# A change to a kernel

A Trainium2 kernel in raw Bass. Each change is traced through the code before it is run; then its result is given, and at the end why.

## The inputs

From the reference program:

~~~python
kernel_name = 'mk_gnn_ffn_d2_gnn_r32_d45c2d'
~~~

The reference program's inputs, by name, type and shape:

~~~text
x: float32 [256, 512]
src: int32 [4352]
dst: int32 [4352]
edge_type_32: int32 [4352]
edge_weight1: float32 [4352, 1]
L0_gnn_weight: float32 [512, 512]
L0_gnn_bias: float32 [512]
L0_ffn_gate_w: float32 [64, 512]
L0_ffn_gate_b: float32 [64]
L0_ffn_w1: float32 [64, 512, 256]
L0_ffn_w3: float32 [64, 512, 256]
L0_ffn_w2: float32 [64, 256, 512]
L1_gnn_bases: float32 [8, 512, 512]
L1_gnn_w_comp: float32 [32, 8]
L1_gnn_h_bias: float32 [512]
L1_ffn_W: float32 [8, 512, 512]
~~~

## The kernel

This version passes the check below. Parts that the changes do not touch are left out, as marked.

~~~python
import concourse.bass as bass
from concourse import mybir
from contextlib import ExitStack
def build(nc, x, src, dst, etype, ew, w0, bias0, gate_w, gate_b, w1, w3, w2, bases, w_comp, bias1, wf, out):
    fp32, bf16, i32, u32 = mybir.dt.float32, mybir.dt.bfloat16, mybir.dt.int32, mybir.dt.uint32
    f32r = mybir.dt.float32r
    ALU = mybir.AluOpType
    ACT = mybir.ActivationFunctionType
    AX = mybir.AxisListType.X
    P = 128
    N, D = x.shape
    T = N // P
    K = D // P
    EDGES = src.shape[0]
    EC = EDGES // P
    E, _, M = w1.shape
    MC = M // P
    R, B = w_comp.shape
    NBIN = wf.shape[0]
    G, TOPG, TOPK, SCALE = 8, 4, 8, 2.5
    GE = E // G
    EPS = 1e-5
    BINS = [-1.5, -1.0, -0.5, 0.0, 0.5, 1.0, 1.5]
    W = 64
    NS = 8
    PR = 4
    HALF = NS // 2
    ROUNDS = E // 2 // PR
    U = K * D
    NP = E // 2
    NOVMAX = 32
    NEG, TAKEN = -1.0e30, -3.0e30
    CELLS = N * N
    ROWS = CELLS + P
    table = nc.dram_tensor("cell_table", [ROWS, B], fp32, kind="Internal").ap()
    ctx = ExitStack()
    with ctx:
        def sb(name, shape, dt=fp32):
            return ctx.enter_context(nc.sbuf_tensor(name, shape, dt))
        def sem(name):
            return ctx.enter_context(nc.semaphore(name))
        ring13 = sb("ring13", [P, NS, U])
        with nc.sbuf_tensor("ring2", [P, NS, M * D // P], fp32) as ring2:
            pass
        wsp = sb("split_units", [P, 2, 2, U], f32r)
        cellw = sb("split_cells", [P, 2, 2, T * N], f32r)
        fr = sb("split_arena", [P, 6144], f32r)
        extra = sb("extra", [P, EDGES])
        areg = sb("areg", [P, EDGES])
        pa = sb("pair_arena", [P, 5121 + 1024])
        xcur = sb("xcur", [P, T, D])
# ... lines 52 to 54 left out
        before = sb("before", [P, P])
# ... lines 56 to 67 left out
        warm = sb("warm", [P, 1])
        src_i = sb("src_i", [P, EC], i32)
        dst_i = sb("dst_i", [P, EC], i32)
        srcf = sb("srcf", [P, EC])
        dstf = sb("dstf", [P, EC])
        key = sb("key", [P, EC])
        ew_sb = sb("ew_sb", [P, EC])
        wc_sb = sb("wc_sb", [R, B])
        wcb = sb("wcomp_thirds", [R, 3, B], bf16)
        coef = sb("coef", [P, EC, B])
        csum = coef
        idx = sb("idx", [P, EC], u32)
        idx_now = sb("idx_now", [P, 1], u32)
        csum_now = sb("csum_now", [P, B])
        waiter = sb("waiter", [P, 1])
        gateb_sb = sb("gateb_sb", [P, E])
        gT = sb("gT", [P, K, E])
        sel = sb("sel", [P, T, E])
        gw = sb("gw", [P, T, E])
        rankm = sb("rankm", [P, T, E])
        gsc = sb("gsc", [P, T, 16])
        v8 = sb("v8", [P, T, 8])
        grep = sb("grep", [P, T, 16])
        gmask = sb("gmask", [P, T, G])
        gpen = sb("gpen", [P, T, G])
        den = sb("den", [P, T])
# ... lines 94 to 112 left out
        NH = EC // 2
# ... lines 114 to 123 left out
        atab = areg[:, 0:T * N * B].rearrange("p (t d b) -> p t d b", t=T, b=B)
        zero = pa[:, 0:ROWS * B // P // 8]
# ... lines 126 to 143 left out
        hb = pa[:, 3073:4609].bitcast(bf16).rearrange("p (i t d) -> p i t d", i=3, t=T)
        h_r = extra[:, 0:T * D].rearrange("p (t d) -> p t d", t=T)
        xw = pa[:, 1792:2048].rearrange("p (k s) -> p k s", k=K)
        hw = pa[:, 2048:2176].rearrange("p (m s) -> p m s", m=MC)
        PTw = pa[:, 2304:2560]
        yw = pa[:, 2560:3072]
        PT = fr[:, 3840:4352].rearrange("p (u t s) -> p u t s", u=2, t=T)
        yy = fr[:, 4352:5376].rearrange("p (h d) -> p h d", h=2)
        zz = fr[:, 0:4096].rearrange("p (u h k n) -> p u h k n", u=2, h=2, k=K)
        mrow = extra[:, 0:NBIN * N].rearrange("p (b n) -> p b n", b=NBIN)
        yb = fr[:, 0:4096].rearrange("p (u h t d) -> p u h t d", u=2, h=2, t=T)
        def cells(part, b):
            return cellw[:, part, b % 2].rearrange("p (t d) -> p t d", t=T)
        hT3 = fr[:, 4096:6144].rearrange("p (h k n) -> p h k n", h=2, k=K)
        ps = ctx.enter_context(nc.psum_tensor("ps", [P, 8, 512], fp32))
        s_x, s_w0, s_edges, s_ew, s_wc, s_rel = (sem(n) for n in (
            "x_loaded", "w0_loaded", "edges_loaded", "ew_loaded", "wcomp_loaded", "relations_loaded"))
        s_gate, s_gateb, s_b0, s_b1 = (sem(n) for n in ("gate_loaded", "gateb_loaded", "bias0_loaded", "bias1_loaded"))
        s_up13 = [sem(f"w13_pair{i}_loaded") for i in range(HALF)]
        s_down2 = [sem(f"w2_pair{i}_loaded") for i in range(HALF)]
        s_mat = [sem(f"matrix{i}_loaded") for i in range(NS)]
        s_zeroset, s_zeroed, s_cellsum, s_scat, s_atab = (sem(n) for n in (
            "zero_set", "table_zeroed", "cell_sums_made", "scattered", "table_loaded"))
        s_const, s_dve, s_pool = sem("constants_made"), sem("dve_chain"), sem("pool_chain")
        s_key, s_onehot, s_keyrow, s_keyrow_sb, s_eq, s_relh = (sem(n) for n in (
            "key_made", "onehots_made", "keyrow_done", "keyrow_copied", "equalities_made", "relation_onehot_made"))
        s_coefps, s_coef, s_csps = sem("coef_product"), sem("coef_made"), sem("cellsum_product")
        s_adj, s_T0, s_T0sb, s_o0, s_h1, s_hT, s_hTsb = (sem(n) for n in (
            "adj_made", "adj_h_product", "adj_h_copied", "gcn_product", "h1_made", "hT_done", "hT_copied"))
        s_gT, s_gTsb, s_logit, s_score, s_sel, s_rank, s_route, s_ovtab = (sem(n) for n in (
            "gateT_done", "gateT_copied", "logits_done", "scores_made", "selected", "ranks_done", "routed", "overflow_listed"))
        s_P, s_xgp, s_xg, s_PTp, s_PT = (sem(n) for n in (
            "onehot_made", "gather_done", "gathered_copied", "PT_and_slot_weight_product", "PT_copied"))
        s_uhi, s_ulo, s_uused, s_up, s_used = (sem(n) for n in (
            "matrix_hi", "matrix_lo", "matrices_used", "up_done", "down_done"))
        s_sg, s_hid, s_T, s_hidT, s_gsp, s_gs = (sem(n) for n in (
            "silu_made", "hidden_made", "hidden_transposed", "hiddenT_copied", "slot_weight_product", "slot_weight"))
        s_yh, s_yl, s_comb, s_h1st, s_rest, s_hb, s_ovd = (sem(n) for n in (
            "y_hi", "y_lo", "combined", "thirds_act", "rests_pool", "h_thirds_made", "overflow_diag"))
        s_wcb = sem("wcomp_thirds_made")
        s_mrow_sb, s_hml, s_h0 = sem("mask_rows_copied"), sem("masked_lo_made"), sem("h0_made")
        s_now = sem("chunk_in_place")
        s_alo_first, s_mrow_first, s_hml_first = (sem(n) for n in (
            "first_cells_lo", "first_mask_rows_in_sbuf", "first_masked_lo"))
        s_ahi, s_alo, s_h2T, s_h2Tsb, s_rel_out, s_bin_out = (sem(n) for n in (
            "cells_hi", "cells_lo", "h2T_done", "h2T_copied", "relational_sum_done", "binned_sum_done"))
        s_ohread, s_y0, s_y0sb, s_lk, s_lkT, s_y0d = (sem(n) for n in (
            "onehots_read", "xw_product", "xw_copied", "links_copied", "links_transposed", "xw_scaled"))
        o_w, o_P, o_xgp, o_xg, o_gs, o_PT, o_up, o_silu, o_hh, o_T, o_Tc, o_down, o_y, o_done = (
            sem("over_" + n) for n in ("loaded", "onehot", "gather", "xg_copied", "slot_weight", "PT_copied", "up",
                                       "silu", "hidden", "transposed", "hiddenT_copied", "down", "y_copied", "done"))
        s_h2, s_cused, s_yzhi, s_yzlo, s_h3, s_h3T, s_h3Tsb = (sem(n) for n in (
# ... lines 196 to 201 left out
        def _(sp):
            sp.dma_start(xcur[:, :, :], x.rearrange("(t p) d -> p t d", p=P)).then_inc(s_x, 16)
            sp.dma_start(w0_sb, w0.rearrange("(p k) o -> p k o", k=K)).then_inc(s_w0, 16)
            def load_13(q, j):
                for i in range(2):
                    one = bass.ds(2 * q + i, 1)
                    slot = 2 * j + i
                    sp.dma_start(ring13[:, slot, 0:U // 2],
                                 w1[one].rearrange("a (p k) m -> p (a k m)", k=K)).then_inc(s_up13[j], 16)
                    sp.dma_start(ring13[:, slot, U // 2:U],
                                 w3[one].rearrange("a (p k) m -> p (a k m)", k=K)).then_inc(s_up13[j], 16)
            def load_2(q, j):
                for i in range(2):
                    sp.dma_start(ring2[:, 2 * j + i, :],
                                 w2[bass.ds(2 * q + i, 1)].rearrange("a (p k) m -> p (a k m)", k=MC)).then_inc(s_down2[j], 16)
            for q in range(HALF):
                load_13(q, q)
                load_2(q, q)
            with sp.Fori(1, ROUNDS) as r:
                for j in range(HALF):
                    sp.wait_ge(s_up, r * HALF - HALF + j + 1)
                    load_13(r * HALF + j, j)
                    sp.wait_ge(s_used, r * HALF - HALF + j + 1)
                    load_2(r * HALF + j, j)
            def load_matrix(b):
                of = bases[b] if b < B else wf[b - B]
                for half in range(2):
                    cols = slice(half * U // 2, (half + 1) * U // 2)
                    sp.dma_start(ring13[:, b % NS, cols],
                                 of.rearrange("(p k) o -> p (k o)", k=K)[:, cols]).then_inc(s_mat[b % NS], 16)
            for b in range(NS):
                sp.wait_ge(s_up, NP - HALF + b // 2 + 1)
                load_matrix(b)
            sp.wait_ge(s_ovtab, 1)
            nov = sp.value_load(ov_i[0:1, NOVMAX:NOVMAX + 1], min_val=0, max_val=NOVMAX - 1)
            with sp.If(nov > 0):
                with sp.Fori(0, nov) as v:
                    one = bass.ds(sp.value_load(ov_i[0:1, bass.ds(v, 1)], min_val=0, max_val=E - 1), 1)
                    sp.wait_ge(o_done, v + 1)
                    sp.dma_start(extra[:, 0:1024], w1[one].rearrange("a (p k) m -> p (a k m)", k=K)).then_inc(o_w, 16)
                    sp.dma_start(extra[:, 1024:2048], w3[one].rearrange("a (p k) m -> p (a k m)", k=K)).then_inc(o_w, 16)
                    sp.dma_start(extra[:, 2048:3072], w2[one].rearrange("a (p k) m -> p (a k m)", k=MC)).then_inc(o_w, 16)
            for b in range(NS, B + NBIN):
                sp.wait_ge(s_ulo, 2 * (b - NS) + 2)
                load_matrix(b)
            for t in range(T):
                sp.wait_ge(s_fin, t + 1)
                sp.dma_start(out[t * P:(t + 1) * P, :], xcur[:, t, :]).then_inc(s_out, 16)
            sp.wait_ge(s_out, 16 * T)
        @block.gpsimd
        def _(pool):
            gp = nc.gpsimd
            chain = [0]
            def link(ins):
                chain[0] += 1
                ins.then_inc(s_pool, 1)
                pool.wait_ge(s_pool, chain[0])
            gp.iota(iota_n[:, :], [[1, N]], base=0, channel_multiplier=0, allow_small_or_imprecise_dtypes=True)
            gp.iota(iota_w[:, :], [[1, W]], base=0, channel_multiplier=0, allow_small_or_imprecise_dtypes=True)
            gp.iota(spare[:, :], [[1, 1]], base=CELLS, channel_multiplier=1, allow_small_or_imprecise_dtypes=True)
            gp.iota(pidx[:, :], [[1, 1]], base=0, channel_multiplier=1, allow_small_or_imprecise_dtypes=True)
            gp.memset(gsc[:, :, :], NEG)
            for i, edge in enumerate(BINS):
                gp.memset(bins[:, i + 1:i + 2], edge)
            link(gp.memset(ones[:, :], 1.0))
            gp.memset(onesb[:, :], 1.0)
            gp.affine_select(out=ident[:, :], in_=ones[:, :], compare_op=ALU.is_equal, fill=0.0, base=0,
                             pattern=[[-1, P]], channel_multiplier=1)
            gp.affine_select(out=before[:, :], in_=ones[:, :], compare_op=ALU.is_gt, fill=0.0, base=0,
                             pattern=[[1, P]], channel_multiplier=-1).then_inc(s_const, 1)
            pool.wait_ge(s_const, 1)
            gp.tensor_copy(identb[:, :], ident[:, :]).then_inc(s_const, 1)
            gp.memset(zero, 0.0).then_inc(s_zeroset, 1)
            pool.wait_ge(s_rel, 16)
            pool.wait_ge(s_const, 1)
            gp.tensor_scalar(relh, rel_i, pidx[0:R, 0:1], None, ALU.is_equal).then_inc(s_relh, 1)
            pool.wait_ge(s_ohread, EC)
            pool.wait_ge(s_h1, 1)
            pool.wait_ge(s_h1st, 1)
            gp.tensor_tensor(h_r, h[:, :, :], hb[:, 0], ALU.subtract).then_inc(s_rest, 1)
            pool.wait_ge(s_h1st, 2)
            gp.tensor_tensor(h_r, h_r, hb[:, 1], ALU.subtract).then_inc(s_rest, 1)
            pool.wait_ge(s_hb, 1)
            for c in range(EC):
                if c % 4 == 0:
                    pool.wait_ge(s_keyrow_sb, c // 4 + 1)
                last = gp.tensor_scalar(eq[:, c, :], keyrow[:, c, :], key[:, c:c + 1], None, ALU.is_equal)
            link(last)
            gp.tensor_tensor(eqb, eq, before[:, :].unsqueeze(1).to_broadcast([P, EC, P]),
                             ALU.mult).then_inc(s_eq, 1)
            pool.wait_ge(s_zeroed, 128)
            pool.wait_ge(s_cellsum, 1)
            link(gp.tensor_scalar(isdup[:, :], dup[:, :], 0.0, None, ALU.is_gt))
            link(gp.tensor_scalar(idxf[:, :], key[:, :], spare[:, 0:1], None, ALU.subtract))
            link(gp.tensor_tensor(idxf[:, :], idxf[:, :], isdup[:, :], ALU.mult))
            link(gp.tensor_tensor(idxf[:, :], key[:, :], idxf[:, :], ALU.subtract))
            link(gp.tensor_copy(idx[:, :], idxf[:, :]))
            def scatter(c, one):
                if not (isinstance(c, int) and c == 0):
                    pool.wait_ge(s_scat, 16 * c)
                gp.tensor_copy(idx_now[:, :], idx[:, one])
                gp.tensor_copy(csum_now[:, :], csum[:, one, :].rearrange("p c b -> p (c b)")).then_inc(s_now, 1)
                pool.wait_ge(s_now, c + 1)
                gp.tensor_tensor(waiter[:, :], spare[:, :], spare[:, :], ALU.add)
                gp.indirect_dma_start(out=table, out_offset=bass.IndirectOffsetOnAxis(ap=idx_now[:, :], axis=0),
                                      in_=csum_now[:, :], in_offset=None, compute_op=ALU.add).then_inc(s_scat, 16)
            scatter(0, slice(0, 1))
            with pool.Fori(1, EC) as c:
                scatter(c, bass.ds(c, 1))
            pool.wait_ge(s_scat, 16 * EC)
            pool.dma_start(areg[:, 0:T * N * B].rearrange("p (t r) -> p t r", t=T),
                           table[0:CELLS, :].rearrange("(t p d) b -> p t (d b)", t=T, p=P)).then_inc(s_atab, 16)
            pool.wait_ge(s_ahi, 1)
            pool.wait_ge(s_atab, 16)
            gp.tensor_tensor(cells(1, 0), atab[:, :, :, 0], cells(0, 0).bitcast(fp32), ALU.subtract).then_inc(s_alo_first, 1)
            pool.wait_ge(s_h3Tsb, 2)
            pool.wait_ge(s_mrow_first, 1)
            for b in range(1, NBIN):
                if b >= 2:
                    pool.wait_ge(s_mrow_sb, b // 2)
                if b >= 2:
                    pool.wait_ge(s_uused, B + b - 1)
                gp.tensor_tensor(zz[:, b % 2, 1], hT3[:, 1].bitcast(fp32),
                                 mrow[:, b, :].unsqueeze(1).to_broadcast([P, K, N]), ALU.mult).then_inc(s_hml, 1)
        @block.scalar
        def _(act):
            sc = nc.scalar
            ints = "(p c) -> p c"
# ... lines 330 to 336 left out
            act.dma_start(bias0_sb, bias0.rearrange("(a e) -> a e", a=1).broadcast_to([P, D])).then_inc(s_b0, 16)
            act.dma_start(bias1_sb[:, :], bias1.rearrange("(a e) -> a e", a=1).broadcast_to([P, D])).then_inc(s_b1, 16)
            act.wait_ge(s_const, 1)
            sc.activation(den[:, 0:1], ones[:, 0:1], ACT.Sigmoid)
            act.wait_ge(s_T0, 1)
            sc.copy(hT[:, :, :], ps[:, 6:8, :].rearrange("p a (k n) -> p (a k) n", k=2)).then_inc(s_T0sb, 1)
            act.wait_ge(s_gT, 1)
            sc.copy(gT[:, :, :], ps[:, 4, 0:K * E].rearrange("p (k e) -> p k e", k=K)).then_inc(s_gTsb, 1)
            for t in range(T):
                act.wait_ge(s_y0, t + 1)
                sc.copy(y0[:, t, :], ps[:, t, :]).then_inc(s_y0sb, 1)
            act.wait_ge(s_zeroset, 1)
            tz = table.rearrange("(p r) b -> p (r b)", p=P)
            q = ROWS * B // P // 8
            for i in range(8):
                act.dma_start(tz[:, i * q:(i + 1) * q], zero).then_inc(s_zeroed, 16)
            for g in range((EC + 3) // 4):
                n = min(4, EC - 4 * g)
                act.wait_ge(s_keyrow, g + 1)
                sc.copy(areg[:, g * 512:g * 512 + n * P], ps[:, g % 2, 0:n * P]).then_inc(s_keyrow_sb, 1)
            act.wait_ge(s_h1, 1)
            sc.copy(hb[:, 0], h[:, :, :]).then_inc(s_h1st, 1)
            act.wait_ge(s_hT, 1)
            sc.copy(hT[:, 0:2, :], ps[:, 2, :].rearrange("p (k n) -> p k n", k=2)).then_inc(s_hTsb, 1)
            act.wait_ge(s_logit, 1)
            sc.activation(scores[:, :, :], ps[:, 4, 0:T * E].rearrange("p (t e) -> p t e", t=T),
                          ACT.Sigmoid).then_inc(s_score, 1)
            act.wait_ge(s_rest, 1)
# ... lines 365 to 367 left out
            def gathered(p, u):
                act.wait_ge(s_xgp, p + 1)
                sc.copy(xg[:, u], ps[:, 0, :].rearrange("p (k s) -> p k s", k=K)).then_inc(s_xg, 1)
            def y_hi(p):
                act.wait_ge(s_used, p + 1)
                sc.copy(yy[:, 0, :], ps[:, 4, :]).then_inc(s_yh, 1)
            def pair(p, u, first=False, last=False):
                act.wait_ge(s_up, p + 1)
                sc.activation(sg, ps[:, 2 + u, 0:M], ACT.Silu).then_inc(s_sg, 1)
                if not first:
                    y_hi(p - 1)
                if not last:
                    gathered(p + 1, 1 - u)
                act.wait_ge(s_T, p + 1)
                sc.copy(hidT, ps[:, 1, 0:MC * P].rearrange("p (m s) -> p m s", m=MC)).then_inc(s_hidT, 1)
            def cells_hi(b):
                if b >= 2:
                    act.wait_ge(s_cused, b - 1)
                sc.copy(cells(0, b), atab[:, :, :, b]).then_inc(s_ahi, 1)
            gathered(0, 0)
            sc.activation(warm[:, :], ones[:, 0:1], ACT.Silu)
            for j in range(PR):
                pair(j, j % 2, first=j == 0)
            with act.Fori(1, ROUNDS - 1) as r:
                for j in range(PR):
                    pair(r * PR + j, j % 2)
            for j in range(PR):
                pair((ROUNDS - 1) * PR + j, j % 2, last=j == PR - 1)
            def matrix_hi(b):
                act.wait_ge(s_mat[b % NS], 32 * (b // NS + 1))
                if b < 2:
                    act.wait_ge(s_used, NP - 2 + 2 * b)
                else:
                    act.wait_ge(s_uused, b - 1)
                for half in range(2):
                    c = slice(half * U // 2, (half + 1) * U // 2)
                    sc.copy(wsp[:, b % 2, 0, c], ring13[:, b % NS, c]).then_inc(s_uhi, 1)
            matrix_hi(0)
            y_hi(NP - 1)
# ... lines 407 to 409 left out
            act.wait_ge(s_comb, NP)
            with act.If(nov > 0):
                with act.Fori(0, nov) as v:
                    act.wait_ge(o_xgp, v + 1)
                    sc.copy(xw, ps[:, 0, 0:K * W].rearrange("p (k s) -> p k s", k=K)).then_inc(o_xg, 1)
# ... lines 415 to 419 left out
            def split_next(b):
                if b + 2 < B + NBIN:
                    matrix_hi(b + 2)
            act.wait_ge(s_h2T, 1)
            sc.copy(hT3[:, 0], ps[:, 6:8, :].rearrange("p a (k n) -> p (a k) n", k=2)).then_inc(s_h2Tsb, 1)
            def based_hi(b):
                act.wait_ge(s_uused, b + 1)
                if b >= 2:
                    act.wait_ge(s_cused, b - 1)
                sc.copy(yb[:, b % 2, 0], ps[:, 2 * (b % 2):2 * (b % 2) + 2, :]).then_inc(s_yzhi, 1)
            for b in range(B):
                based_hi(b)
                split_next(b)
                if b == 1:
                    act.wait_ge(s_atab, 16)
                    cells_hi(0)
                    cells_hi(1)
                if 1 <= b < B - 1:
                    cells_hi(b + 1)
            act.wait_ge(s_h3T, 1)
            sc.copy(hT3[:, 0], ps[:, 4:6, :].rearrange("p a (k n) -> p (a k) n", k=2)).then_inc(s_h3Tsb, 1)
            for g in range(1, NBIN // 2):
                act.wait_ge(s_mrow, 2 * g + 2)
                sc.copy(mrow[:, 2 * g:2 * g + 2, :], ps[:, g, :].rearrange("p (b n) -> p b n", b=2)).then_inc(s_mrow_sb, 1)
            for b in range(B, B + NBIN):
                split_next(b)
        @block.vector
        def _(dve):
            v_ = nc.vector
            chain = [0]
            def link(ins):
                chain[0] += 1
                ins.then_inc(s_dve, 1)
                dve.wait_ge(s_dve, chain[0])
            def matrix_lo(b):
                for half in range(2):
                    c = slice(half * U // 2, (half + 1) * U // 2)
                    dve.wait_ge(s_uhi, 2 * b + half + 1)
                    v_.tensor_tensor(wsp[:, b % 2, 1, c], ring13[:, b % NS, c], wsp[:, b % 2, 0, c].bitcast(fp32),
                                     ALU.subtract).then_inc(s_ulo, 1)
            def rsqrt(out_, in_, add):
                link(v_.tensor_scalar(nw_v[:, :], in_, add, None, ALU.add))
                link(v_.tensor_scalar(nw_i[:, :], nw_v[:, :].bitcast(i32), 1, None, ALU.logical_shift_right))
                link(v_.tensor_scalar(out_.bitcast(i32), nw_i[:, :], -1.0, float(0x5F3759DF), ALU.mult, ALU.add))
                for _ in range(3):
                    link(v_.scalar_tensor_tensor(out=nw_t[:, :], in0=out_, scalar=-0.5, in1=nw_v[:, :],
                                                 op0=ALU.mult, op1=ALU.mult))
                    link(v_.tensor_tensor(nw_t[:, :], nw_t[:, :], out_, ALU.mult))
                    link(v_.scalar_tensor_tensor(out=out_, in0=nw_t[:, :], scalar=1.5, in1=out_,
                                                 op0=ALU.add, op1=ALU.mult))
            def norm_stats(begun=False):
                if not begun:
                    for t in range(T):
                        link(v_.bn_stats(stats[:, t, :], xcur[:, t, :]))
                for t in range(T):
                    link(v_.bn_aggr(mv[:, t, :], stats[:, t, :]))
                rsqrt(rstd[:, :], mv[:, :, 1], EPS)
# ... lines 477 to 485 left out
            v_.scalar_tensor_tensor(out=key[:, :], in0=srcf[:, :], scalar=float(N), in1=dstf[:, :],
                                    op0=ALU.mult, op1=ALU.add).then_inc(s_key, 1)
            dve.wait_ge(s_const, 1)
            def onehots(c, one, j, first=False):
                if not first:
                    dve.wait_ge(s_ohread, c - NH + 1)
                v_.tensor_scalar(S1[:, j, :], iota_n[:, :], srcf[:, one], None, ALU.is_equal)
                v_.tensor_scalar(D1[:, j, :], iota_n[:, :], dstf[:, one], None, ALU.is_equal).then_inc(s_onehot, 1)
            for j in range(NH):
                onehots(j, slice(j, j + 1), j, first=True)
# ... lines 496 to 520 left out
            for t in range(T):
                v_.tensor_scalar(y0[:, t, :], y0[:, t, :], dinv[:, t:t + 1], None, ALU.mult).then_inc(s_y0d, 1)
            for t in range(T):
                dve.wait_ge(s_o0, t + 1)
# ... lines 525 to 550 left out
            for t in range(T):
                link(v_.match_replace(out=grep[:, t, :], in_to_replace=v8[:, t, :], in_values=gsc[:, t, :],
                                      imm_value=TAKEN))
            link(v_.tensor_scalar(gmask[:, :, :], grep[:, :, 0:G], 2 * NEG, None, ALU.is_lt))
            link(v_.tensor_scalar(gpen[:, :, :], gmask[:, :, :], 1.0, -NEG, ALU.subtract, ALU.mult))
            sv = s[:, :, :].rearrange("p t (g e) -> p (t g) e", g=G)
            gmv = gmask[:, :, :].rearrange("p t g -> p (t g)").unsqueeze(2).to_broadcast([P, T * G, GE])
            gpv = gpen[:, :, :].rearrange("p t g -> p (t g)").unsqueeze(2).to_broadcast([P, T * G, GE])
            link(v_.tensor_tensor(sv, sv, gmv, ALU.mult))
            link(v_.tensor_tensor(sv, sv, gpv, ALU.add))
            for t in range(T):
                link(v_.max(v8[:, t, :], s[:, t, :]))
                link(v_.match_replace(out=rep[:, t, :], in_to_replace=v8[:, t, :], in_values=s[:, t, :],
                                      imm_value=TAKEN))
            v_.tensor_scalar(sel[:, :, :], rep[:, :, :], 2 * NEG, None, ALU.is_lt).then_inc(s_sel, 1)
            dve.wait_ge(s_sel, 1)
            link(v_.tensor_tensor(gw[:, :, :], scores[:, :, :], sel[:, :, :], ALU.mult))
            link(v_.tensor_reduce(den[:, :], gw[:, :, :], AX, ALU.add))
            link(v_.reciprocal(den[:, :], den[:, :]))
            for t in range(T):
                link(v_.tensor_scalar(gw[:, t, :], gw[:, t, :], den[:, t:t + 1], SCALE, ALU.mult, ALU.mult))
            dve.wait_ge(s_rank, 1)
            link(v_.scalar_tensor_tensor(out=rankm[:, :, :], in0=ps[:, 5, 0:T * E].rearrange("p (t e) -> p t e", t=T),
                                         scalar=1.0, in1=sel[:, :, :], op0=ALU.add, op1=ALU.mult))
            link(v_.tensor_scalar(rankm[:, :, :], rankm[:, :, :], -1.0, None, ALU.add))
            iota_b = iota_w[:, :].unsqueeze(1).to_broadcast([P, 2, W])
            def make_onehots(p, u):
                for t in range(T):
                    ranks = rankm[:, t, bass.ds(2 * p, 2)].unsqueeze(2).to_broadcast([P, 2, W])
                    last = v_.tensor_tensor(Pb[:, u, t].rearrange("p (i s) -> p i s", i=2), iota_b, ranks, ALU.is_equal)
                last.then_inc(s_P, 1)
            dve.wait_ge(s_zeroed, 128)
            make_onehots(0, 0)
            make_onehots(1, 1)
            link(v_.tensor_copy(gwb[:, :, :, 0], gw[:, :, :]))
            link(v_.tensor_tensor(gw_r[:, :, :], gw[:, :, :], gwb[:, :, :, 0], ALU.subtract))
            link(v_.tensor_copy(gwb[:, :, :, 1], gw_r[:, :, :]))
            link(v_.tensor_tensor(gw_r[:, :, :], gw_r[:, :, :], gwb[:, :, :, 1], ALU.subtract))
            v_.tensor_copy(gwb[:, :, :, 2], gw_r[:, :, :]).then_inc(s_route, 1)
            v_.tensor_copy(cnt[:, :], ps[:, 5, T * E:T * E + E]).then_inc(s_sel, 1)
            GS = T * P
            def slot_weights(p):
                for i in range(2):
                    rows = slice(i * W, (i + 1) * W)
                    last = v_.tensor_reduce(gs[rows, :], ps[rows, 5, GS + 3 * i:GS + 3 * i + 3], AX, ALU.add)
                last.then_inc(s_gs, 1)
            def y_lo(p):
                dve.wait_ge(s_yh, p + 1)
                v_.tensor_tensor(yy[:, 1, :], ps[:, 4, :], yy[:, 0, :].bitcast(fp32), ALU.subtract).then_inc(s_yl, 1)
            def edge_sums_out():
                dve.wait_ge(s_csps, 1)
                v_.tensor_copy(dup[:, :], ps[:, 5, EC * B:EC * (B + 1)])
                v_.tensor_copy(csum[:, :, :], ps[:, 5, 0:EC * B].rearrange("p (c b) -> p c b", b=B)).then_inc(s_cellsum, 1)
                o = EC * (B + 1)
                v_.tensor_copy(ov_i[:, 0:NOVMAX], ps[:, 5, o:o + NOVMAX])
                v_.tensor_copy(ov_k[:, :], ps[:, 5, o + NOVMAX:o + 2 * NOVMAX]).then_inc(o_done, 1)
                v_.tensor_copy(ov_i[:, NOVMAX:NOVMAX + 1], oincl[:, E - 1:E]).then_inc(s_ovtab, 1)
            def pair(p, u, first=False, last=False, edges=False, ahead=True):
                dve.wait_ge(s_gs, p + 1)
                dve.wait_ge(s_sg, p + 1)
                v_.scalar_tensor_tensor(out=hid, in0=ps[:, 2 + u, M:2 * M], scalar=gs[:, 0:1], in1=sg,
                                        op0=ALU.mult, op1=ALU.mult).then_inc(s_hid, 1)
                if edges:
                    edge_sums_out()
                if not first:
                    y_lo(p - 1)
                dve.wait_ge(s_PTp, p + 1)
                if not last:
                    slot_weights(p + 1)
                v_.tensor_copy(PT[:, u], ps[:, 5, 0:T * P].rearrange("p (t s) -> p t s", t=T)).then_inc(s_PT, 1)
                if ahead:
                    make_onehots(p + 2, u)
            def list_windows():
# ... lines 624 to 636 left out
                v_.tensor_scalar(ov_d[:, 0:NOVMAX], ident[:, 0:NOVMAX], ov_e[:, 0:1], None, ALU.mult)
                v_.tensor_scalar(ov_d[:, NOVMAX:], ident[:, 0:NOVMAX], ov_m[:, 0:1], None, ALU.mult).then_inc(s_ovd, 1)
                dve.wait_ge(s_coef, 1)
                link(v_.tensor_copy(coef3[:, :, 0, :], coef[:, :, :]))
# ... lines 641 to 652 left out
            for j in range(PR):
                pair((ROUNDS - 1) * PR + j, j % 2, last=j == PR - 1, ahead=j < PR - 2)
            def cells_lo(b):
                dve.wait_ge(s_ahi, b + 1)
                v_.tensor_tensor(cells(1, b), atab[:, :, :, b], cells(0, b).bitcast(fp32), ALU.subtract).then_inc(s_alo, 1)
            matrix_lo(0)
            y_lo(NP - 1)
# ... lines 660 to 663 left out
            with dve.If(nov > 0):
                with dve.Fori(0, nov) as v:
# ... lines 666 to 671 left out
                    dve.wait_ge(o_xgp, v + 1)
                    v_.tensor_reduce(gs[0:W, :], ps[0:W, 1, MC * P:MC * P + 3], AX, ALU.add).then_inc(o_gs, 1)
                    dve.wait_ge(o_gs, v + 1)
                    dve.wait_ge(o_silu, v + 1)
# ... lines 676 to 681 left out
            for t in range(T):
                link(v_.tensor_tensor(xcur[:, t, :], xcur[:, t, :], ps[:, 6 + t, :], ALU.add))
            norm_stats()
            for t in range(T):
                v_.tensor_scalar(h[:, t, :], xcur[:, t, :], mv[:, t, 0:1], rstd[:, t:t + 1],
                                 ALU.subtract, ALU.mult).then_inc(s_h2, 1)
            dve.wait_ge(s_h2Tsb, 1)
            v_.tensor_tensor(hT3[:, 1], ps[:, 6:8, :].rearrange("p a (k n) -> p (a k) n", k=2),
                             hT3[:, 0].bitcast(fp32), ALU.subtract).then_inc(s_h2Tsb, 1)
            dve.wait_ge(s_b1, 16)
            for t in range(T):
                link(v_.tensor_tensor(xcur[:, t, :], xcur[:, t, :], bias1_sb[:, :], ALU.add))
            link(v_.memset(above[:, :, 0:1], 1.0))
            link(v_.memset(above[:, :, NBIN:NBIN + 1], 0.0))
            def split_next(b):
                if b + 2 < B + NBIN:
                    matrix_lo(b + 2)
            def based_lo(b):
                dve.wait_ge(s_yzhi, b + 1)
                v_.tensor_tensor(yb[:, b % 2, 1], ps[:, 2 * (b % 2):2 * (b % 2) + 2, :],
                                 yb[:, b % 2, 0].bitcast(fp32), ALU.subtract).then_inc(s_yzlo, 1)
            for b in range(B):
                based_lo(b)
                if b + 1 < B:
                    split_next(b)
                if b == 1:
                    cells_lo(1)
                if 1 <= b < B - 1:
                    cells_lo(b + 1)
            for t in range(T):
                dve.wait_ge(s_rel_out, t + 1)
                link(v_.tensor_tensor(xcur[:, t, :], xcur[:, t, :], ps[:, 4 + t, :], ALU.add))
                link(v_.bn_stats(stats[:, t, :], xcur[:, t, :]))
            norm_stats(begun=True)
            for t in range(T):
                v_.tensor_scalar(h[:, t, :], xcur[:, t, :], mv[:, t, 0:1], rstd[:, t:t + 1],
                                 ALU.subtract, ALU.mult).then_inc(s_h3, 1)
            dve.wait_ge(s_h3, T)
            for t in range(T):
                link(v_.tensor_scalar(above[:, t, 1:NBIN], bins[:, 1:NBIN], h[:, t, 0:1], None, ALU.is_lt))
            v_.tensor_tensor(binm[:, :, :], above[:, :, 0:NBIN], above[:, :, 1:NBIN + 1], ALU.subtract).then_inc(s_mb, 1)
            dve.wait_ge(s_mrow, 2)
            v_.tensor_copy(mrow[:, 0:2, :], ps[:, 0, :].rearrange("p (b n) -> p b n", b=2)).then_inc(s_mrow_first, 1)
            def masked(b, part, done):
                if b >= 2:
                    dve.wait_ge(s_mrow_sb, b // 2)
                    dve.wait_ge(s_uused, B + b - 1)
                v_.tensor_tensor(zz[:, b % 2, part], hT3[:, part].bitcast(fp32),
                                 mrow[:, b, :].unsqueeze(1).to_broadcast([P, K, N]), ALU.mult).then_inc(done, 1)
# ... lines 731 to 733 left out
            v_.tensor_tensor(hT3[:, 1], ps[:, 4:6, :].rearrange("p a (k n) -> p (a k) n", k=2),
                             hT3[:, 0].bitcast(fp32), ALU.subtract).then_inc(s_h3Tsb, 1)
            dve.wait_ge(s_h3Tsb, 2)
            masked(0, 1, s_hml_first)
# ... lines 738 to 742 left out
            for t in range(T):
                dve.wait_ge(s_bin_out, t + 1)
                v_.tensor_tensor(xcur[:, t, :], xcur[:, t, :], ps[:, 6 + t, :], ALU.add).then_inc(s_fin, 1)
        @block.tensor
        def _(pe):
            mm = nc.tensor.matmul
            tr = nc.tensor.transpose
            def transpose_h(bank, done, ready=None):
                for t in range(T):
                    if ready is not None:
                        pe.wait_ge(ready, t + 1)
                    for k in range(K):
                        o = (k % 2) * N + t * P
                        last = tr(ps[:, bank + k // 2, o:o + P], h[:, t, k::K], ident[:, :])
                last.then_inc(done, 1)
# ... lines 758 to 760 left out
            def count(c):
                pe.wait_ge(s_onehot, c + 1)
                for t in range(T):
                    last = mm(ps[:, 2 + t, 0:N], S1[:, c % NH, t * P:(t + 1) * P], D1[:, c % NH, :],
                              start=c == 0, stop=c == EC - 1)
                last.then_inc(s_ohread, 1)
# ... lines 767 to 792 left out
            def key_rows(g):
                if g >= 2:
                    pe.wait_ge(s_keyrow_sb, g - 1)
                for c in range(4 * g, min(4 * g + 4, EC)):
                    last = mm(ps[:, g % 2, (c % 4) * P:(c % 4 + 1) * P], key[:, c:c + 1].to_broadcast([P, P]),
                              ident[:, :], start=True, stop=True)
                last.then_inc(s_keyrow, 1)
# ... lines 800 to 820 left out
            def keep_clock_up(n):
                for _ in range(n):
                    mm(ps[:, 0, :], identb[:, :], hb[:, 0, 0, :], start=True, stop=True)
# ... lines 824 to 833 left out
            def split_product(out_, pairs, n, start=True, stop=True):
                for k in range(n):
                    (xh, xl), (wh, wl) = pairs(k)
                    mm(out_, xh, wh, start=start and k == 0, stop=False, skip_group_check=True)
                    mm(out_, xh, wl, start=False, stop=False, skip_group_check=True)
                    last = mm(out_, xl, wh, start=False, stop=stop and k == n - 1, skip_group_check=True)
                return last
            def gather(p, u):
                pe.wait_ge(s_P, p + 1)
                for k in range(K):
                    for i in range(3):
                        for t in range(T):
                            last = mm(ps[:, 0, k * P:(k + 1) * P], hb[:, i, t, k::K], Pb[:, u, t, :],
                                      start=i == 0 and t == 0, stop=i == 2 and t == T - 1)
                last.then_inc(s_xgp, 1)
            def weights(p, u):
                for t in range(T):
                    last = mm(ps[:, 5, T * P:T * P + 6], Pb[:, u, t, :],
                              gwb[:, t, bass.ds(2 * p, 2), :].rearrange("p e i -> p (e i)"),
                              start=t == 0, stop=t == T - 1)
                return last
            def up(p, j, u, done):
                pe.wait_ge(s_xg, p + 1)
                pe.wait_ge(s_up13[j], 64 * done)
                w13 = ring13[:, 2 * j:2 * j + 2, :].rearrange("p i (a k m) -> p i a k m", a=2, k=K)
                for k in range(K):
                    for i in range(2):
                        rows = slice(i * W, (i + 1) * W)
                        last = mm(ps[rows, 2 + u, :], xg[:, u, k, rows], w13[:, i, :, k, :], start=k == 0, stop=k == K - 1)
                last.then_inc(s_up, 1)
            def down(p, j, done):
                pe.wait_ge(s_hidT, p + 1)
                pe.wait_ge(s_down2[j], 32 * done)
                for m in range(MC):
                    for i in range(2):
                        rows = slice(i * W, (i + 1) * W)
                        last = mm(ps[rows, 4, :], hidT[:, m, rows], ring2[:, 2 * j + i, m * D:(m + 1) * D],
                                  start=m == 0, stop=m == MC - 1)
                last.then_inc(s_used, 1)
            def combine(p, u, start):
                pe.wait_ge(s_yl, p + 1)
                pe.wait_ge(s_PT, p + 1)
                for t in range(T):
                    for h_ in range(2):
                        last = mm(ps[:, 6 + t, :], PT[:, u, t, :], yy[:, h_, :], start=start and h_ == 0, stop=True,
                                  skip_group_check=True)
                last.then_inc(s_comb, 1)
            def edge_sums():
                pe.wait_ge(s_eq, 1)
                pe.wait_ge(s_ovd, 2)
                pe.wait_ge(s_PT, PR - 1)
                pe.wait_ge(s_gs, PR)
                for c in range(EC):
                    for i in range(3):
                        last = mm(ps[:, 5, c * B:(c + 1) * B], eq[:, c, :], coef3[:, c, i, :], start=i == 0, stop=i == 2)
                for c in range(EC):
                    last = mm(ps[:, 5, EC * B + c:EC * B + c + 1], eqb[:, c, :], onesb[:, :], start=True, stop=True)
                o = EC * (B + 1)
                mm(ps[:, 5, o:o + 2 * NOVMAX], ones[:, :], ov_d[:, :], start=True, stop=True).then_inc(s_csps, 1)
            def pair(p, j, done, first=False, second=False, last=False, edges=False):
                u = j % 2
                up(p, j, u, done)
                if not first:
                    down(p - 1, (j - 1) % HALF, done if j > 0 else done - 1)
                if edges:
                    edge_sums()
                if not last:
                    gather(p + 1, 1 - u)
                pe.wait_ge(s_gs, p + 1)
                if not first:
                    pe.wait_ge(s_PT, p)
                if edges:
                    pe.wait_ge(s_cellsum, 1)
                    pe.wait_ge(o_done, 1)
                if not last:
                    weights(p + 1, 1 - u)
                pe.wait_ge(s_hid, p + 1)
                for m in range(MC):
                    last_t = tr(ps[:, 1, m * P:(m + 1) * P], hid[:, m::MC], ident[:, :])
                last_t.then_inc(s_T, 1)
                for t in range(T):
                    last_t = mm(ps[:, 5, t * P:(t + 1) * P], Pb[:, u, t, :], identb[:, :], start=True, stop=True)
                last_t.then_inc(s_PTp, 1)
                if not first:
                    combine(p - 1, 1 - u, second)
# ... lines 919 to 970 left out
            def unit_parts(e, k):
                return [wsp[:, e % 2, part, k * D:(k + 1) * D] for part in range(2)]
            keep_clock_up(20)
            def based_place(b, t):
                return ps[:, 2 * (b % 2) + t, :]
            def first_base_product():
                pe.wait_ge(s_ulo, 2)
                pe.wait_ge(s_h2Tsb, 1)
                for t in range(T):
                    for k in range(K):
                        for part in range(2):
                            mm(based_place(0, t), hT3[:, 0, k, t * P:(t + 1) * P], unit_parts(0, k)[part],
                               start=k == 0 and part == 0, stop=False, skip_group_check=True)
                pe.wait_ge(s_h2Tsb, 2)
                for t in range(T):
                    for k in range(K):
                        last = mm(based_place(0, t), hT3[:, 1, k, t * P:(t + 1) * P], unit_parts(0, k)[0],
                                  start=False, stop=k == K - 1, skip_group_check=True)
                last.then_inc(s_uused, 1)
            def base_product(b):
                pe.wait_ge(s_ulo, 2 * b + 2)
                if b >= 2:
                    pe.wait_ge(s_yzlo, b - 1)
                for t in range(T):
                    last = split_product(based_place(b, t),
                                         lambda k: ([hT3[:, h_, k, t * P:(t + 1) * P] for h_ in range(2)], unit_parts(b, k)), K)
                last.then_inc(s_uused, 1)
            def links_product(b):
                pe.wait_ge(s_yzlo, b + 1)
                if b == 0:
                    pe.wait_ge(s_alo_first, 1)
                else:
                    pe.wait_ge(s_alo, b)
                for dt in range(T):
                    last = split_product(ps[:, 4 + dt, :],
                                         lambda st: ([cells(h_, b)[:, st, dt * P:(dt + 1) * P] for h_ in range(2)],
                                                     [yb[:, b % 2, h_, st, :] for h_ in range(2)]),
                                         T, start=b == 0, stop=b == B - 1)
                    if b == B - 1:
                        last.then_inc(s_rel_out, 1)
                if b < B - 1:
                    last.then_inc(s_cused, 1)
            transpose_h(6, s_h2T, ready=s_h2)
            first_base_product()
            for b in range(B):
# ... lines 1016 to 1028 left out
            for t in range(T):
                for k in range(K):
                    for i, w in enumerate(unit_parts(0, k)):
                        mm(ps[:, 6 + t, :], zz[:, 0, 0, k, t * P:(t + 1) * P], w, start=k == 0 and i == 0, stop=False,
                           skip_group_check=True)
# ... lines 1034 to 1051 left out
_INS = ["x", "src", "dst", "edge_type_32", "edge_weight1", "L0_gnn_weight", "L0_gnn_bias", "L0_ffn_gate_w",
        "L0_ffn_gate_b", "L0_ffn_w1", "L0_ffn_w3", "L0_ffn_w2", "L1_gnn_bases", "L1_gnn_w_comp",
        "L1_gnn_h_bias", "L1_ffn_W"]
def kernel(**inputs):
# ... lines 1056 to 1061 left out
    for name in _INS:
        a = _np.ascontiguousarray(inputs[name])
        arrays[f"in_{name}_dram"] = a
        args.append(nc.dram_tensor(f"in_{name}_dram", a.shape, _mybir.dt.from_np(a.dtype), kind="ExternalInput").ap())
    n, d = arrays["in_x_dram"].shape
    res = nc.dram_tensor("out_0_dram", (n, d), _mybir.dt.float32, kind="ExternalOutput").ap()
# ... lines 1068 to 1071 left out
~~~

## The check

Each version is built for the chip and then run in the instruction-level simulator with its race detector on. The run must end, and the outputs must be finite and agree with the reference within bounds. A version can fail by a data race, a semaphore race, a deadlock, NaN or inf, wrong values, a read of memory that it has not written, or a refusal by the build. The simulator fills memory that was never written with NaN and refuses most reads of bytes that still belong to an earlier tile.

## Change 1, to the kernel above

~~~diff
--- before.py
+++ after.py
@@ -32,7 +32,7 @@
     NEG, TAKEN = -1.0e30, -3.0e30
     CELLS = N * N
     ROWS = CELLS + P
-    table = nc.dram_tensor("cell_table", [ROWS, B], fp32, kind="Internal").ap()
+    tables = [nc.dram_tensor(f"cell_table{i}", [ROWS, B], fp32, kind="Internal").ap() for i in range(2)]
     ctx = ExitStack()
     with ctx:
         def sb(name, shape, dt=fp32):
@@ -77,8 +77,8 @@
         coef = sb("coef", [P, EC, B])
         csum = coef
         idx = sb("idx", [P, EC], u32)
-        idx_now = sb("idx_now", [P, 1], u32)
-        csum_now = sb("csum_now", [P, B])
+        idx_now = sb("idx_now", [P, 2], u32)
+        csum_now = sb("csum_now", [P, 2, B])
         waiter = sb("waiter", [P, 1])
         gateb_sb = sb("gateb_sb", [P, E])
         gT = sb("gT", [P, K, E])
@@ -162,8 +162,9 @@
         s_up13 = [sem(f"w13_pair{i}_loaded") for i in range(HALF)]
         s_down2 = [sem(f"w2_pair{i}_loaded") for i in range(HALF)]
         s_mat = [sem(f"matrix{i}_loaded") for i in range(NS)]
-        s_zeroset, s_zeroed, s_cellsum, s_scat, s_atab = (sem(n) for n in (
-            "zero_set", "table_zeroed", "cell_sums_made", "scattered", "table_loaded"))
+        s_zeroset, s_zeroed, s_cellsum, s_atab, s_tabsum = (sem(n) for n in (
+            "zero_set", "tables_zeroed", "cell_sums_made", "tables_loaded", "tables_added"))
+        s_scat = [sem("scattered_even"), sem("scattered_odd")]
         s_const, s_dve, s_pool = sem("constants_made"), sem("dve_chain"), sem("pool_chain")
         s_key, s_onehot, s_keyrow, s_keyrow_sb, s_eq, s_relh = (sem(n) for n in (
             "key_made", "onehots_made", "keyrow_done", "keyrow_copied", "equalities_made", "relation_onehot_made"))
@@ -232,6 +233,7 @@
             for b in range(NS):
                 sp.wait_ge(s_up, NP - HALF + b // 2 + 1)
                 load_matrix(b)
+            sp.wait_ge(s_tabsum, 1)
             sp.wait_ge(s_ovtab, 1)
             nov = sp.value_load(ov_i[0:1, NOVMAX:NOVMAX + 1], min_val=0, max_val=NOVMAX - 1)
             with sp.If(nov > 0):
@@ -289,31 +291,38 @@
             link(last)
             gp.tensor_tensor(eqb, eq, before[:, :].unsqueeze(1).to_broadcast([P, EC, P]),
                              ALU.mult).then_inc(s_eq, 1)
-            pool.wait_ge(s_zeroed, 128)
+            pool.wait_ge(s_zeroed, 256)
             pool.wait_ge(s_cellsum, 1)
             link(gp.tensor_scalar(isdup[:, :], dup[:, :], 0.0, None, ALU.is_gt))
             link(gp.tensor_scalar(idxf[:, :], key[:, :], spare[:, 0:1], None, ALU.subtract))
             link(gp.tensor_tensor(idxf[:, :], idxf[:, :], isdup[:, :], ALU.mult))
             link(gp.tensor_tensor(idxf[:, :], key[:, :], idxf[:, :], ALU.subtract))
             link(gp.tensor_copy(idx[:, :], idxf[:, :]))
-            def scatter(c, one):
-                if not (isinstance(c, int) and c == 0):
-                    pool.wait_ge(s_scat, 16 * c)
-                gp.tensor_copy(idx_now[:, :], idx[:, one])
-                gp.tensor_copy(csum_now[:, :], csum[:, one, :].rearrange("p c b -> p (c b)")).then_inc(s_now, 1)
+            def scatter(i, c, one, odd):
+                if not (isinstance(i, int) and i == 0):
+                    pool.wait_ge(s_scat[odd], 16 * i)
+                gp.tensor_copy(idx_now[:, odd:odd + 1], idx[:, one])
+                gp.tensor_copy(csum_now[:, odd], csum[:, one, :].rearrange("p c b -> p (c b)")).then_inc(s_now, 1)
                 pool.wait_ge(s_now, c + 1)
                 gp.tensor_tensor(waiter[:, :], spare[:, :], spare[:, :], ALU.add)
-                gp.indirect_dma_start(out=table, out_offset=bass.IndirectOffsetOnAxis(ap=idx_now[:, :], axis=0),
-                                      in_=csum_now[:, :], in_offset=None, compute_op=ALU.add).then_inc(s_scat, 16)
-            scatter(0, slice(0, 1))
-            with pool.Fori(1, EC) as c:
-                scatter(c, bass.ds(c, 1))
-            pool.wait_ge(s_scat, 16 * EC)
-            pool.dma_start(areg[:, 0:T * N * B].rearrange("p (t r) -> p t r", t=T),
-                           table[0:CELLS, :].rearrange("(t p d) b -> p t (d b)", t=T, p=P)).then_inc(s_atab, 16)
+                gp.indirect_dma_start(out=tables[odd], out_offset=bass.IndirectOffsetOnAxis(ap=idx_now[:, odd:odd + 1], axis=0),
+                                      in_=csum_now[:, odd], in_offset=None, compute_op=ALU.add).then_inc(s_scat[odd], 16)
+            for odd in range(2):
+                scatter(0, odd, slice(odd, odd + 1), odd)
+            with pool.Fori(1, EC // 2) as i:
+                for odd in range(2):
+                    scatter(i, 2 * i + odd, bass.ds(2 * i + odd, 1), odd)
+            for odd, to in enumerate((areg, extra)):
+                pool.wait_ge(s_scat[odd], 16 * (EC // 2))
+                pool.dma_start(to[:, 0:T * N * B].rearrange("p (t r) -> p t r", t=T),
+                               tables[odd][0:CELLS, :].rearrange("(t p d) b -> p t (d b)", t=T, p=P)).then_inc(s_atab, 16)
+            pool.wait_ge(s_atab, 32)
+            gp.tensor_tensor(areg[:, 0:T * N * B], areg[:, 0:T * N * B], extra[:, 0:T * N * B], ALU.add).then_inc(s_tabsum, 1)
             pool.wait_ge(s_ahi, 1)
-            pool.wait_ge(s_atab, 16)
+            pool.wait_ge(s_tabsum, 1)
             gp.tensor_tensor(cells(1, 0), atab[:, :, :, 0], cells(0, 0).bitcast(fp32), ALU.subtract).then_inc(s_alo_first, 1)
+            pool.wait_ge(s_ahi, 2)
+            gp.tensor_tensor(cells(1, 1), atab[:, :, :, 1], cells(0, 1).bitcast(fp32), ALU.subtract).then_inc(s_alo, 1)
             pool.wait_ge(s_h3Tsb, 2)
             pool.wait_ge(s_mrow_first, 1)
             for b in range(1, NBIN):
@@ -346,10 +355,11 @@
                 act.wait_ge(s_y0, t + 1)
                 sc.copy(y0[:, t, :], ps[:, t, :]).then_inc(s_y0sb, 1)
             act.wait_ge(s_zeroset, 1)
-            tz = table.rearrange("(p r) b -> p (r b)", p=P)
             q = ROWS * B // P // 8
-            for i in range(8):
-                act.dma_start(tz[:, i * q:(i + 1) * q], zero).then_inc(s_zeroed, 16)
+            for table in tables:
+                tz = table.rearrange("(p r) b -> p (r b)", p=P)
+                for i in range(8):
+                    act.dma_start(tz[:, i * q:(i + 1) * q], zero).then_inc(s_zeroed, 16)
             for g in range((EC + 3) // 4):
                 n = min(4, EC - 4 * g)
                 act.wait_ge(s_keyrow, g + 1)
@@ -391,6 +401,9 @@
             with act.Fori(1, ROUNDS - 1) as r:
                 for j in range(PR):
                     pair(r * PR + j, j % 2)
+            act.wait_ge(s_tabsum, 1)
+            cells_hi(0)
+            cells_hi(1)
             for j in range(PR):
                 pair((ROUNDS - 1) * PR + j, j % 2, last=j == PR - 1)
             def matrix_hi(b):
@@ -430,10 +443,6 @@
             for b in range(B):
                 based_hi(b)
                 split_next(b)
-                if b == 1:
-                    act.wait_ge(s_atab, 16)
-                    cells_hi(0)
-                    cells_hi(1)
                 if 1 <= b < B - 1:
                     cells_hi(b + 1)
             act.wait_ge(s_h3T, 1)
@@ -579,7 +588,7 @@
                     ranks = rankm[:, t, bass.ds(2 * p, 2)].unsqueeze(2).to_broadcast([P, 2, W])
                     last = v_.tensor_tensor(Pb[:, u, t].rearrange("p (i s) -> p i s", i=2), iota_b, ranks, ALU.is_equal)
                 last.then_inc(s_P, 1)
-            dve.wait_ge(s_zeroed, 128)
+            dve.wait_ge(s_zeroed, 256)
             make_onehots(0, 0)
             make_onehots(1, 1)
             link(v_.tensor_copy(gwb[:, :, :, 0], gw[:, :, :]))
@@ -704,8 +713,6 @@
                 based_lo(b)
                 if b + 1 < B:
                     split_next(b)
-                if b == 1:
-                    cells_lo(1)
                 if 1 <= b < B - 1:
                     cells_lo(b + 1)
             for t in range(T):
~~~

### Trace

1. The hunks in order.
 - One DRAM `table` becomes `tables[0..1]`.
 - `idx_now` grows to [P,2] and `csum_now` to [P,2,B].
 - `s_scat` becomes a pair, and `s_tabsum` is new.
 - sp waits on `s_tabsum` before its overflow loads.
 - The pool scatter alternates tables, loads them into `areg` and `extra`, adds them, and makes both `cells(1,0)` and `cells(1,1)`, the latter with an increment of `s_alo`.
 - act zeroes two tables and runs `cells_hi(0)` and `cells_hi(1)` before the last round instead of at b == 1.
 - DVE waits for 256 on `s_zeroed` and loses `cells_lo(1)`.

2. Shapes. `ring13` halves hold K*M = 1024 columns. `hb` spans 1536 fp32 words, read as three bf16 thirds of T*D, which fits T = 2, D = 512, K = 4. Then N = 256. `areg` serves both as key rows (EC*128 columns) and as `T*N*B` cells, so T*N*B ≤ EDGES. `extra` has the same width, so the second destination fits. The SBUF growth is a few words per partition; the total cannot be formed and the growth is small.

3. Zeroing. `for table in tables:` with eight `act.dma_start(...).then_inc(s_zeroed, 16)` each gives 16 * 16 = 256. Pool and DVE both wait for 256, which only the full set of completions meets. `zero` keeps its bytes until DVE, which builds one-hots in that arena, passes `dve.wait_ge(s_zeroed, 256)`. The counts agree.

4. Scatter loop by hand.
 - i = 0: odd 0 has c = 0, no wait on `s_scat`, `s_now` to 1; odd 1 has c = 1, `s_now` to 2.
 - i = 1: odd 0 waits `s_scat[0]` ≥ 16 before rewriting column 0, then `s_now` ≥ 3; odd 1 waits `s_scat[1]` ≥ 16, then `s_now` ≥ 4.
 - Last i = EC//2 - 1: c = EC-2 and EC-1.

 Does an in-flight DMA still read a staging column that is being rewritten? Each column has its own semaphore, and the wait for 16*i covers all i earlier DMAs on it. The Trainium skill's DMA page warns that two in-flight DMAs sharing one semaphore can fill each other's counts; here each parity has one in flight, so the warning does not bite.

5. Two accumulates may now be in flight at once. The same page says an accumulate reads its destination and writes it later with nothing holding the bytes. They go to `tables[0]` and `tables[1]`, separate DRAM tensors; within one table they are serialised by `s_scat[odd]`. Repeated indices within one chunk still go to the spare rows through `isdup`. An odd EC would drop a chunk; `NH = EC // 2` and half-buffer one-hots suggest an even EC.

6. Loading and adding. `pool.wait_ge(s_scat[odd], 16 * (EC // 2))` precedes each load. Both loads raise `s_atab`, and the only wait is for 32, which needs both complete. The add reads SBUF only, fp32, legal on GpSimd, and increments `s_tabsum`. Pool itself waits `s_tabsum` before its next read of `areg`, which answers the rule about different Q7 cores.

7. Is `extra` free at that time? Its printed users are `h_r`, `mrow` and the overflow weights. `h_r` is finished with the thirds, and pool passed `s_hb` long before. Overflow loads on sp now follow `sp.wait_ge(s_tabsum, 1)`. `mrow` is written only after the relational sum, which needs `s_alo_first`, hence the add. Other aliases are in left-out lines 114 to 123. If the equality one-hots live there, `s_cellsum` follows the PE products that read them.

8. Can act's `act.wait_ge(s_tabsum, 1)` before the last round hang? Pool needs `s_zeroed` (act, issued earlier), `s_keyrow_sb` (act, earlier) and `s_cellsum`. That last one comes from `edge_sums_out`, which follows PE `edge_sums` with waits `s_PT` ≥ PR-1 and `s_gs` ≥ PR, so it belongs to the pair at the end of round 0. The call site is left out, but those thresholds fit. Pool's scatter needs nothing from the last round. sp also waits on `s_tabsum` only after its first NS matrix loads, so no cycle appears.

9. `cells_hi(0)` and `cells_hi(1)` now write `cellw` before the last PR pairs. Printed code uses `cellw` only through `cells`; hidden aliases are not guessed at. `s_ahi` goes to 1 and 2 by act, and `cells_hi(2)` brings 3 after `act.wait_ge(s_cused, 1)`. The removed `act.wait_ge(s_atab, 16)` is replaced by the stronger `s_tabsum` wait, and DVE gets its order on `areg` through `s_ahi`.

10. Who increments `s_alo` now? Pool: `gp.tensor_tensor(cells(1, 1), ...).then_inc(s_alo, 1)`. DVE: `cells_lo(2)` and up, also `.then_inc(s_alo, 1)`. PE: `links_product(b)` waits `s_alo` ≥ b, so b = 1 is meant to be met by pool. Can DVE's increment come first? DVE runs `cells_lo(2)` in its b = 1 trip after `dve.wait_ge(s_ahi, 3)`. Act raises `s_ahi` to 3 after `s_cused` ≥ 1, raised by `links_product(0)`. That product waits only `s_yzlo` ≥ 1 and `s_alo_first` ≥ 1.

11. Following the order backward: `s_alo_first` comes from pool's `cells(1,0)` instruction, the one before `cells(1,1)`. It says nothing of the later pool instruction. Between them pool waits `s_ahi` ≥ 2, an order into pool, not out of it. Pool's next outputs, `s_hml`, come after `s_h3Tsb`, too late. So no path leads from pool's `s_alo` increment to DVE's first one.

12. The consequence: `s_alo` = 1 may mean that `cells(1,1)` is ready, or that DVE made `cells(1,2)` while `cells(1,1)` is unfinished. PE's wait for 1 in `links_product(1)` can be met by either, and PE would then read `cellw[:, 1, 1]` early. In typical timing pool finishes `cells(1,1)` during the last expert round, long before, so values would come out right. A detector that works from orderings still sees two unordered increments under one threshold. Before the change DVE alone raised `s_alo`, and pool had the separate `s_alo_first`.

13. Other shared counts: waits for `s_alo` ≥ 2 need pool's increment and DVE's first together, or two of DVE's. DVE's second follows `links_product(1)`, which waited only for that same ambiguous count, so the doubt carries on.

14. Weighing. Staging columns, tables, loads, `extra` and the waits that could hang all close on printed lines, apart from hidden aliases. The open fault is `s_alo`, raised by both pool and DVE without an order and waited on by PE with a count either can meet. The forecast is a semaphore race at `links_product(1)`; a data race on `cells(1,1)` is the same fault seen one step later.

Verdict before the run: it fails with a semaphore race (chance of passing: 12 in 100).

### Result

The version failed with a semaphore race.

~~~text
SemaphoreRace: PE (I-3072) waits for semaphore $192 cells_lo >= 1, which can be met by Pool (I-441) (incremented it to 1) and also by DVE (I-1464) (incremented it to 2): on hardware the wait may pass after either.
~~~

## Trying a fix

Steps 10 to 12 found this fault. PE (I-3072) is the wait for `s_alo` ≥ 1 in `links_product(1)`; Pool (I-441) raises it to 1 with `cells(1, 1)`, and DVE (I-1464) raises it to 2 with `cells_lo(2)`, unordered after Pool's increment.

~~~diff
--- before.py
+++ after.py
@@ -715,4 +715,6 @@
                     split_next(b)
                 if 1 <= b < B - 1:
+                    if b == 1:
+                        dve.wait_ge(s_alo, 1)
                     cells_lo(b + 1)
             for t in range(T):
~~~

DVE now raises `s_alo` only after Pool's increment, so count 1 always means `cells(1, 1)`, and every later count keeps its value. Pool reaches that increment after `s_ahi` ≥ 2, which act gives before the last expert round, so the new wait closes no cycle. The remaining risk is a second fault hidden behind this one, in arena aliases on left-out lines; most of the program had already run, so it weighs little. Chance of passing: 88 in 100.

The patched version passed the check.

The pass confirms that the missing order was the only fault that the check found; the patched version was not run on a chip. The patch cures it: `cells_lo(2)` now follows Pool's `cells(1, 1)`, so from that point on DVE gives up overlap with that instruction, while its earlier work may still overlap it. The same wait in act's b = 1 trip, before `cells_hi(2)`, would also give the order, through `s_ahi`.

## Why change 1 failed

The deciding rule is that an increment which a wait for at least a count did not count, but which could meet the wait in place of one that it counted, is safe only when it is ordered after that wait or after the increments that it counted. Before the change DVE alone raised `s_alo`, in its own order, and Pool raised `s_alo_first`. The Trainium skill's overview page says engines synchronize only through semaphores, so on a chip PE could read `cells(1, 1)` early if Pool were late. That was not run; Pool's work is likely finished well before.

The trace in hindsight. Steps 10 to 12 decided it, and they hold. Steps 7 and 9 left hidden aliases open, step 8 inferred the `edge_sums` call site, and step 5 assumed an even EC. Step 14 therefore overstates when it says that all but hidden aliases closes on printed lines. The failing run alone does not settle these. The pass of the patched version, with the same scatter, loads and counts and one more wait in DVE, supports them in the simulator only. Step 13's doubt about waits for 2 and above ends too, since Pool's increment now always comes first.

To carry over. When one item of a series moves to another engine, check whether the semaphore counting that series gains a second producer. If it does, trace back from each wait for at least a count: an increment that the wait does not count, but that could meet it in place of one that it does count, must be ordered after the wait or after the increments that it does count.
